# Reordering the per-group step schedule of the DLRM tower and pacing the row gathers on the gram rounds

A Trainium2 kernel in raw Bass, reviewed for correctness before it was run.

## The reference

~~~python
import numpy as np
import jax
import jax.numpy as jnp
def _softmax(x, axis=-1):
    return jax.nn.softmax(x, axis=axis)
def _gelu(x):
    return jax.nn.gelu(x, approximate=True)
def _silu(x):
    return jax.nn.silu(x)
def _sigmoid(x):
    return jax.nn.sigmoid(x)
def _layernorm(x, axis=-1, eps=1e-05):
    m = jnp.mean(x, axis=axis, keepdims=True)
    v = jnp.var(x, axis=axis, keepdims=True)
    return (x - m) / jnp.sqrt(v + eps)
def _scatter_add(tgt, idx, src, axis=0):
    return tgt.at[idx].add(src)
def _segment_sum(src, seg, n):
    return jax.ops.segment_sum(src, seg, n)
kernel_name = 'mk_dlrm_tower_d1_rec_r8_f29b60'
def setup_inputs(seed: int=0):
    np.random.seed(seed)
    _w = jnp.asarray
    def _rec_inputs():
        import jax
        import jax.numpy as jnp
        _tk = jax.random.key(seed)
        ids = jnp.stack([jax.random.randint(jax.random.fold_in(_tk, 200 + f), (2048,), 0, v, jnp.int32) for f, v in enumerate([1000, 125000, 12500, 1250, 12500, 1000, 1250, 1000, 1000, 1000, 12500, 1000, 1250, 1250, 1250, 1000, 1000, 12500, 1250, 1250, 1000, 1000, 1250, 1000, 1250, 12500])], axis=1)
        tbl_0 = 0.05 * jax.random.normal(jax.random.fold_in(_tk, 500 + 0), (1000, 128), jnp.float32)
        tbl_1 = 0.05 * jax.random.normal(jax.random.fold_in(_tk, 500 + 1), (125000, 128), jnp.float32)
        tbl_2 = 0.05 * jax.random.normal(jax.random.fold_in(_tk, 500 + 2), (12500, 128), jnp.float32)
        tbl_3 = 0.05 * jax.random.normal(jax.random.fold_in(_tk, 500 + 3), (1250, 128), jnp.float32)
        tbl_4 = 0.05 * jax.random.normal(jax.random.fold_in(_tk, 500 + 4), (12500, 128), jnp.float32)
        tbl_5 = 0.05 * jax.random.normal(jax.random.fold_in(_tk, 500 + 5), (1000, 128), jnp.float32)
        tbl_6 = 0.05 * jax.random.normal(jax.random.fold_in(_tk, 500 + 6), (1250, 128), jnp.float32)
        tbl_7 = 0.05 * jax.random.normal(jax.random.fold_in(_tk, 500 + 7), (1000, 128), jnp.float32)
        tbl_8 = 0.05 * jax.random.normal(jax.random.fold_in(_tk, 500 + 8), (1000, 128), jnp.float32)
        tbl_9 = 0.05 * jax.random.normal(jax.random.fold_in(_tk, 500 + 9), (1000, 128), jnp.float32)
        tbl_10 = 0.05 * jax.random.normal(jax.random.fold_in(_tk, 500 + 10), (12500, 128), jnp.float32)
        tbl_11 = 0.05 * jax.random.normal(jax.random.fold_in(_tk, 500 + 11), (1000, 128), jnp.float32)
        tbl_12 = 0.05 * jax.random.normal(jax.random.fold_in(_tk, 500 + 12), (1250, 128), jnp.float32)
        tbl_13 = 0.05 * jax.random.normal(jax.random.fold_in(_tk, 500 + 13), (1250, 128), jnp.float32)
        tbl_14 = 0.05 * jax.random.normal(jax.random.fold_in(_tk, 500 + 14), (1250, 128), jnp.float32)
        tbl_15 = 0.05 * jax.random.normal(jax.random.fold_in(_tk, 500 + 15), (1000, 128), jnp.float32)
        tbl_16 = 0.05 * jax.random.normal(jax.random.fold_in(_tk, 500 + 16), (1000, 128), jnp.float32)
        tbl_17 = 0.05 * jax.random.normal(jax.random.fold_in(_tk, 500 + 17), (12500, 128), jnp.float32)
        tbl_18 = 0.05 * jax.random.normal(jax.random.fold_in(_tk, 500 + 18), (1250, 128), jnp.float32)
        tbl_19 = 0.05 * jax.random.normal(jax.random.fold_in(_tk, 500 + 19), (1250, 128), jnp.float32)
        tbl_20 = 0.05 * jax.random.normal(jax.random.fold_in(_tk, 500 + 20), (1000, 128), jnp.float32)
        tbl_21 = 0.05 * jax.random.normal(jax.random.fold_in(_tk, 500 + 21), (1000, 128), jnp.float32)
        tbl_22 = 0.05 * jax.random.normal(jax.random.fold_in(_tk, 500 + 22), (1250, 128), jnp.float32)
        tbl_23 = 0.05 * jax.random.normal(jax.random.fold_in(_tk, 500 + 23), (1000, 128), jnp.float32)
        tbl_24 = 0.05 * jax.random.normal(jax.random.fold_in(_tk, 500 + 24), (1250, 128), jnp.float32)
        tbl_25 = 0.05 * jax.random.normal(jax.random.fold_in(_tk, 500 + 25), (12500, 128), jnp.float32)
        _rk = jax.random.fold_in(_tk, 7)
        r_dense_features = -0.000520686 + 1.00062 * jax.random.normal(jax.random.fold_in(_rk, 101), (2048, 128), jnp.float32)
        W_top1 = 0.0405887 * jax.random.normal(jax.random.fold_in(_tk, 801), (607, 512), jnp.float32)
        W_top2 = 0.0441942 * jax.random.normal(jax.random.fold_in(_tk, 802), (512, 256), jnp.float32)
        W_top3 = 0.0625 * jax.random.normal(jax.random.fold_in(_tk, 803), (256, 1), jnp.float32)
        b_top1 = jnp.zeros((512,), jnp.float32)
        b_top2 = jnp.zeros((256,), jnp.float32)
        return (r_dense_features, ids, tbl_0, tbl_1, tbl_2, tbl_3, tbl_4, tbl_5, tbl_6, tbl_7, tbl_8, tbl_9, tbl_10, tbl_11, tbl_12, tbl_13, tbl_14, tbl_15, tbl_16, tbl_17, tbl_18, tbl_19, tbl_20, tbl_21, tbl_22, tbl_23, tbl_24, tbl_25, W_top1, b_top1, W_top2, b_top2, W_top3)
    r_dense_features, ids, tbl_0, tbl_1, tbl_2, tbl_3, tbl_4, tbl_5, tbl_6, tbl_7, tbl_8, tbl_9, tbl_10, tbl_11, tbl_12, tbl_13, tbl_14, tbl_15, tbl_16, tbl_17, tbl_18, tbl_19, tbl_20, tbl_21, tbl_22, tbl_23, tbl_24, tbl_25, W_top1, b_top1, W_top2, b_top2, W_top3 = _rec_inputs()
    def _L0_rec_setup():
        import jax, jax.numpy as jnp
        import numpy as np
        F = 26
        N = F + 1
        _TRIU_I, _TRIU_J = np.triu_indices(N, k=1)
        key = jax.random.key(seed)
        k1, k2 = jax.random.split(key)
        B, D = (2048, 128)
        dense_features = jax.random.normal(k1, (B, D), dtype=jnp.float32)
        sparse_features = jax.random.normal(k2, (B, F, D), dtype=jnp.float32)
        return {'dense_features': dense_features, 'sparse_features': sparse_features}
    _L0_rec_all = _L0_rec_setup()
    _L0_rec_in = {k: v for k, v in _L0_rec_all.items() if k in ()}
    del _L0_rec_all
    return {'r_dense_features': r_dense_features, 'ids': ids, 'tbl_0': tbl_0, 'tbl_1': tbl_1, 'tbl_2': tbl_2, 'tbl_3': tbl_3, 'tbl_4': tbl_4, 'tbl_5': tbl_5, 'tbl_6': tbl_6, 'tbl_7': tbl_7, 'tbl_8': tbl_8, 'tbl_9': tbl_9, 'tbl_10': tbl_10, 'tbl_11': tbl_11, 'tbl_12': tbl_12, 'tbl_13': tbl_13, 'tbl_14': tbl_14, 'tbl_15': tbl_15, 'tbl_16': tbl_16, 'tbl_17': tbl_17, 'tbl_18': tbl_18, 'tbl_19': tbl_19, 'tbl_20': tbl_20, 'tbl_21': tbl_21, 'tbl_22': tbl_22, 'tbl_23': tbl_23, 'tbl_24': tbl_24, 'tbl_25': tbl_25, 'W_top1': W_top1, 'b_top1': b_top1, 'W_top2': W_top2, 'b_top2': b_top2, 'W_top3': W_top3}
def reference(r_dense_features, ids, tbl_0, tbl_1, tbl_2, tbl_3, tbl_4, tbl_5, tbl_6, tbl_7, tbl_8, tbl_9, tbl_10, tbl_11, tbl_12, tbl_13, tbl_14, tbl_15, tbl_16, tbl_17, tbl_18, tbl_19, tbl_20, tbl_21, tbl_22, tbl_23, tbl_24, tbl_25, W_top1, b_top1, W_top2, b_top2, W_top3):
    import jax
    import jax.numpy as jnp
    def _L0_rec_ref(dense_features, sparse_features):
        import jax, jax.numpy as jnp
        import numpy as np
        F = 26
        N = F + 1
        _TRIU_I, _TRIU_J = np.triu_indices(N, k=1)
        combined = jnp.concatenate([dense_features[:, None, :], sparse_features], axis=1)
        interactions = jnp.einsum('bnd,bmd->bnm', combined, combined)
        interactions_flat = interactions[:, _TRIU_I, _TRIU_J]
        return jnp.concatenate([dense_features, interactions_flat], axis=1)
    e = jnp.stack([tbl_0[ids[:, 0]], tbl_1[ids[:, 1]], tbl_2[ids[:, 2]], tbl_3[ids[:, 3]], tbl_4[ids[:, 4]], tbl_5[ids[:, 5]], tbl_6[ids[:, 6]], tbl_7[ids[:, 7]], tbl_8[ids[:, 8]], tbl_9[ids[:, 9]], tbl_10[ids[:, 10]], tbl_11[ids[:, 11]], tbl_12[ids[:, 12]], tbl_13[ids[:, 13]], tbl_14[ids[:, 14]], tbl_15[ids[:, 15]], tbl_16[ids[:, 16]], tbl_17[ids[:, 17]], tbl_18[ids[:, 18]], tbl_19[ids[:, 19]], tbl_20[ids[:, 20]], tbl_21[ids[:, 21]], tbl_22[ids[:, 22]], tbl_23[ids[:, 23]], tbl_24[ids[:, 24]], tbl_25[ids[:, 25]]], axis=1)
    z = _L0_rec_ref(r_dense_features, e)
    z = z.reshape(z.shape[0], -1)
    h = jnp.concatenate([z, r_dense_features], axis=1)
    h = jnp.maximum(h @ W_top1 + b_top1, 0.0)
    h = jnp.maximum(h @ W_top2 + b_top2, 0.0)
    y = h @ W_top3
    return y
_drawn_inputs = setup_inputs
def setup_inputs(seed=0):
    import zlib
    import numpy as np
    out = dict(_drawn_inputs(seed))
    spreads = {'b_top1': (0.0, 0.1), 'b_top2': (0.0, 0.1)}
    factors = {}
    for name, (base, spread) in spreads.items():
        noise = np.random.default_rng([zlib.crc32(name.encode()), seed]).standard_normal(out[name].shape)
        drawn = base * np.exp(spread * noise) if base else spread * noise
        out[name] = jnp.asarray(drawn.astype(out[name].dtype))
    for name, factor in factors.items():
        out[name] = (out[name] * factor).astype(out[name].dtype)
    return out
~~~

## The kernel before

This version passed the check below.

~~~python
from contextlib import ExitStack
import numpy as np
import concourse.bass as bass
from concourse import mybir
F32 = mybir.dt.float32
F32R = mybir.dt.float32r
F16 = mybir.dt.float16
I32 = mybir.dt.int32
ALU = mybir.AluOpType
ACT = mybir.ActivationFunctionType
P = 128
TABLES = 26
N = TABLES + 1
B = 2048
HOT_ROWS = 1000
HOT = 8
ROWS = [1000, 125000, 12500, 1250, 12500, 1000, 1250, 1000, 1000, 1000, 12500, 1000, 1250, 1250, 1250, 1000, 1000,
        12500, 1250, 1250, 1000, 1000, 1250, 1000, 1250, 12500]
HOT_TABLES = [f for f in range(TABLES) if ROWS[f] == HOT_ROWS][:HOT]
GATHERED_TABLES = [f for f in range(TABLES) if f not in HOT_TABLES]
GATHERED = len(GATHERED_TABLES)
FEATURES = [0] + [1 + f for f in GATHERED_TABLES + HOT_TABLES]
HOT_FEATURE = 1 + GATHERED
HOT_P = 125
HOT_STEPS = HOT_ROWS // HOT_P
HALF_STEPS = HOT_STEPS // 2
LOOKUPS = 2 * HOT
TILE_COUNT = B // P
GROUP = 256
GROUPS = B // GROUP
TILES = GROUP // P
SLOTS = 2 * TILES
RAW_PLACES = TILES * N // HOT_STEPS
HALF = N // 2
UNITS = HALF + 1
CHUNKS = 3
UNIT_P = UNITS * N // CHUNKS
H1, H2 = 512, 256
H1_CHUNKS, H2_CHUNKS = H1 // P, H2 // P
BLOCK = 4
TILE_BLOCKS = P // BLOCK
GROUP_BLOCKS = GROUP // BLOCK
ROUND_BLOCKS = 16
TILE_ROUNDS = TILE_BLOCKS // ROUND_BLOCKS
ROUNDS = TILES * TILE_ROUNDS
PER_BANK = 4
TILE_BANKS = -(-HOT_FEATURE // PER_BANK)
TRANSPOSE_USES = TILES * TILE_BANKS
MLP_USES = H1_CHUNKS + H2_CHUNKS + 1
STEPS = [
    "B0 G0 H0 H1 Q0 G1 H2 Q1 H3 S0 Q2 H4 Q3 H5 W0 M0 H6 W1 M1 Q4 M2 H7 W2 M3".split(),
    "G0 H8 M4 H9 Q0 M5 H10 Q1 H11 M6 H12 Q2 H13 W3 Q3 H14 W4 Q4 H15 G1".split(),
]
LAST_STEPS = [
    "G0 Q0 G1 Q1 S0 Q2 M0 Q3 M1 Q4".split(),
    "G0 G1 M2 M3 M4 M5 M6".split(),
]
FIRST_STEPS = "H0 H1 H2 Q0 H3 H4 H5 Q1 H6 H7 H8 Q2 H9 H10 H11 Q3 H12 H13 Q4 H14 H15".split()
def dlrm_tower(nc, dense, ids, hot_ids, row_numbers, tables, w1_dense, w1_again, w1_units, b1, w2, b2, w3, identity, late_rows, bounce, y):
    ctx = ExitStack()
    with ctx:
        def sb(name, shape, dtype):
            return ctx.enter_context(nc.sbuf_tensor(name, shape, dtype))
        def ps(name, shape):
            return ctx.enter_context(nc.psum_tensor(name, shape, F32))
        def sem(name):
            return ctx.enter_context(nc.semaphore(name))
        identity_sb = sb("identity_sb", [P, P], F32)
        late_sb = sb("late_sb", [P, HALF], I32)
        w1d_sb = sb("w1d_sb", [P, H1], F32)
        w1u_hi = sb("w1u_hi", [UNIT_P, CHUNKS, H1], F32R)
        w1u_lo = sb("w1u_lo", [UNIT_P, CHUNKS, H1], F32R)
        w2_hi = sb("w2_hi", [P, H1_CHUNKS, H2], F32R)
        w2_lo = sb("w2_lo", [P, H1_CHUNKS, H2], F32R)
        w3_sb = sb("w3_sb", [P, H2_CHUNKS], F32)
        b1_sb = sb("b1_sb", [P, H1_CHUNKS], F32)
        b2_sb = sb("b2_sb", [P, H2_CHUNKS], F32)
        ids_sb = sb("ids_sb", [P, SLOTS, TABLES], I32)
        rows = sb("rows", [P, TILES, HOT_FEATURE, P], F32)
        hot_ids_sb = sb("hot_ids_sb", [P, B], F16)
        selector = sb("selector", [P, HOT], F16)
        row_numbers_sb = sb("row_numbers_sb", [HOT_P, HOT_STEPS], F32)
        table_hi = sb("table_hi", [HOT_P, HOT, HOT_STEPS, P], F32R)
        table_lo = sb("table_lo", [HOT_P, HOT, HOT_STEPS, P], F32R)
        one_hot = sb("one_hot", [HOT_P, 2, HALF_STEPS, GROUP], F32R)
        embed_t = sb("embed_t", [P, SLOTS, P, N], F32)
        units = sb("units", [P, 2, UNITS, GROUP_BLOCKS], F32)
        packed_hi = sb("packed_hi", [UNIT_P, BLOCK, CHUNKS, GROUP_BLOCKS], F32R)
        packed_lo = sb("packed_lo", [UNIT_P, BLOCK, CHUNKS, GROUP_BLOCKS], F32R)
        hidden1_hi = sb("hidden1_hi", [P, H1_CHUNKS, GROUP], F32R)
        hidden1_lo = sb("hidden1_lo", [P, H1_CHUNKS, GROUP], F32R)
        scratch = sb("scratch", [P, 4, GROUP], F32)
        y_sb = sb("y_sb", [P, TILE_COUNT], F32)
        def by_chunk(at):
            return at.rearrange("p (s c q) -> p s c q", s=BLOCK, c=CHUNKS)
        packed_raw = by_chunk(scratch[0:UNIT_P, 0:CHUNKS, :].rearrange("p c b -> p (c b)"))
        hidden1_raw = scratch[:, 0:2, :]
        last_packed_raw = by_chunk(rows[0:UNIT_P, 0, 0:2 * CHUNKS, :].rearrange("p c d -> p (c d)"))
        hidden2 = scratch[:, 2:4, :]
        y_rows = scratch[0:TILE_COUNT, 0, 0:P]
        place = embed_t[0:HOT_P, TILES:SLOTS].rearrange("p t b f -> p (t b f)")
        raw_tables = []
        for k in range(HOT):
            at = k % RAW_PLACES * HOT_STEPS * P
            raw_tables.append(place[:, at:at + HOT_STEPS * P].rearrange("p (j d) -> p j d", d=P))
        landing = [scratch[:, 0:2, :].rearrange("p c b -> p (c b)"), scratch[:, 2:4, :].rearrange("p c b -> p (c b)"),
                   units[:, 1].rearrange("p k q -> p (k q)")[:, 0:H1]]
        w1a_sb = landing[2]
        transpose_ps = ps("transpose_ps", [P, 2, PER_BANK, P])
        gram_ps = ps("gram_ps", [P, 2, 512])
        hot_ids_ps = ps("hot_ids_ps", [P, 512])
        hot_ps = ps("hot_ps", [P, 512])
        mlp_ps = ps("mlp_ps", [P, 2, 512])
        weights_loaded = sem("weights_loaded")
        pieces_loaded = sem("pieces_loaded")
        const_loaded = sem("const_loaded")
        late_loaded = sem("late_loaded")
        ids_loaded = [sem(f"ids_loaded{i}") for i in range(SLOTS)]
        gathered = [[sem(f"gathered{i}_{u}") for u in range(TILE_BANKS)] for i in range(TILES)]
        dense_loaded = [sem(f"dense_loaded{i}") for i in range(TILES)]
        raw_loaded = [sem(f"raw_loaded{k}") for k in range(HOT)]
        hi_split = sem("hi_split")
        lo_split = sem("lo_split")
        hot_ids_zeroed = sem("hot_ids_zeroed")
        hot_ids_loaded = sem("hot_ids_loaded")
        selector_ready = sem("selector_ready")
        hot_ids_ready = sem("hot_ids_ready")
        one_hot_ready = sem("one_hot_ready")
        hot_ready = sem("hot_ready")
        hot_copied = sem("hot_copied")
        banks_zeroed = sem("banks_zeroed")
        weights_hi = sem("weights_hi")
        weights_lo = sem("weights_lo")
        w1_summed = sem("w1_summed")
        transposed = sem("transposed")
        embed_copied = sem("embed_copied")
        gram_ready = sem("gram_ready")
        late_copied = sem("late_copied")
        early_copied = sem("early_copied")
        units_stored = sem("units_stored")
        units_packed = sem("units_packed")
        units_hi = sem("units_hi")
        units_lo = sem("units_lo")
        hidden1_split = sem("hidden1_split")
        mlp_ready = sem("mlp_ready")
        mlp_copied = sem("mlp_copied")
        y_stored = sem("y_stored")
        pieces = [(landing[c][0:UNIT_P], w1u_hi[:, c, :], w1u_lo[:, c, :]) for c in range(CHUNKS)]
        pieces.append((scratch[:, :, :], w2_hi[:, :, :], w2_lo[:, :, :]))
        def features(u):
            return range(PER_BANK * u, min(HOT_FEATURE, PER_BANK * (u + 1)))
        def gathers(u):
            return [f for f in features(u) if f > 0]
        def gram_slot(i, first, last):
            return gram_ps[:, i % 2, 0:ROUND_BLOCKS * N].rearrange("p (q m) -> p q m", m=N)[:, :, first:last]
        def unit_slot(buf, r, first, last):
            return units[:, buf, first:last, r * ROUND_BLOCKS:(r + 1) * ROUND_BLOCKS].rearrange("p k q -> p q k")
        block = ctx.enter_context(nc.Block())
        @block.sync
        def _(sp):
            def load_ids(t, slot):
                sp.dma_start(ids_sb[:, slot, :], ids[bass.ds(t * P, P), :]).then_inc(ids_loaded[slot], 16)
            def load_dense(t, t2):
                sp.dma_start(rows[:, t2, 0, :], dense[bass.ds(t * P, P), :]).then_inc(dense_loaded[t2], 16)
            def load_hot_table(k):
                if k >= RAW_PLACES:
                    sp.wait_ge(lo_split, k - RAW_PLACES + 1)
                sp.dma_start(raw_tables[k], tables[HOT_TABLES[k]].rearrange("(p j) d -> p j d", p=HOT_P)).then_inc(
                    raw_loaded[k], 16)
            def pack(g, buf, landing):
                sp.wait_ge(early_copied, ROUNDS * (g + 1))
                sp.dma_start(bounce, units[:, buf].rearrange("p k q -> p (k q)")).then_inc(units_stored, 16)
                sp.wait_ge(units_stored, 16 * (g + 1))
                by_row = bounce.rearrange("(s n) x -> s (n x)", s=BLOCK)[:, 0:N * UNITS * GROUP_BLOCKS]
                sp.dma_start(landing.rearrange("p s c q -> p s (c q)"),
                             by_row.rearrange("s (p x) -> p s x", p=UNIT_P)).then_inc(units_packed, 16)
            def group(g, buf, loads=(True, True), last_weights=False, landing=packed_raw):
                for t2 in range(TILES):
                    if loads[0]:
                        sp.wait_ge(transposed, TRANSPOSE_USES * g + TILE_BANKS * (t2 + 1))
                        load_dense(TILES * (g + 1) + t2, t2)
                    if loads[1]:
                        load_ids(TILES * (g + 2) + t2, buf * TILES + t2)
                if last_weights:
                    sp.wait_ge(weights_lo, CHUNKS)
                    sp.dma_start(scratch[:, :, :], w2.rearrange("(c p) h -> p c h", p=P)).then_inc(weights_loaded, 16)
                    sp.dma_start(w1a_sb, w1_again).then_inc(weights_loaded, 16)
                    sp.wait_ge(weights_lo, len(pieces))
                pack(g, buf, landing)
            load_ids(0, 0)
            sp.dma_start(identity_sb[:, :], identity).then_inc(const_loaded, 16)
            sp.dma_start(row_numbers_sb[:, :], row_numbers).then_inc(const_loaded, 16)
            load_hot_table(0)
            load_hot_table(1)
            for slot in range(1, SLOTS):
                load_ids(slot, slot)
            for t2 in range(TILES):
                load_dense(t2, t2)
            sp.dma_start(late_sb[:, :], late_rows).then_inc(late_loaded, 16)
            for k in range(2, min(HOT, RAW_PLACES)):
                load_hot_table(k)
            for c in range(CHUNKS):
                sp.dma_start(pieces[c][0], w1_units.rearrange("(p c) h -> c p h", c=CHUNKS)[c]).then_inc(pieces_loaded, 16)
            sp.dma_start(w1d_sb[:, :], w1_dense).then_inc(weights_loaded, 16)
            sp.dma_start(b1_sb[:, :], b1).then_inc(weights_loaded, 16)
            sp.dma_start(b2_sb[:, :], b2).then_inc(weights_loaded, 16)
            sp.dma_start(w3_sb[:, :], w3).then_inc(weights_loaded, 16)
            for k in range(RAW_PLACES, HOT):
                load_hot_table(k)
            group(0, 0, last_weights=True)
            group(1, 1)
            for i in range(1, GROUPS // 2 - 1):
                group(2 * i, 0)
                group(2 * i + 1, 1)
            group(GROUPS - 2, 0, loads=(True, False))
            sp.wait_ge(units_packed, 16 * (GROUPS - 1))
            group(GROUPS - 1, 1, loads=(False, False), landing=last_packed_raw)
            sp.wait_ge(mlp_copied, MLP_USES * GROUPS + 2)
            sp.dma_start(y.rearrange("(t p) c -> t (p c)", p=P), y_rows).then_inc(y_stored, 16)
            sp.wait_ge(y_stored, 16)
        @block.gpsimd
        def _(pool):
            def gather(i, slot, first):
                t2 = slot % TILES
                pool.wait_ge(ids_loaded[slot], 16 * (i + 1))
                for u in range(TILE_BANKS):
                    if not first:
                        pool.wait_ge(transposed, TILE_BANKS * (SLOTS * i + slot - TILES) + u + 1)
                    for f in gathers(u):
                        table = GATHERED_TABLES[f - 1]
                        nc.gpsimd.indirect_dma_start(
                            rows[:, t2, f, :], None, tables[table],
                            bass.IndirectOffsetOnAxis(ids_sb[:, slot, table:table + 1], 0)).then_inc(gathered[t2][u], 16)
            pool.wait_ge(hot_ids_zeroed, 1)
            nc.gpsimd.dma_start(hot_ids_sb[0:HOT, :], hot_ids).then_inc(hot_ids_loaded, 16)
            for slot in range(SLOTS):
                gather(0, slot, slot < TILES)
            for i in range(1, TILE_COUNT // SLOTS):
                for slot in range(SLOTS):
                    gather(i, slot, False)
        def next_tile(g, buf, t2):
            return (g, buf, 1) if t2 == 0 else (g + 1, 1 - buf, 0)
        @block.scalar
        def _(act):
            def embed_copy(g, buf, t2, u):
                use = t2 * TILE_BANKS + u
                act.wait_ge(transposed, TRANSPOSE_USES * g + use + 1)
                f = features(u)
                out = embed_t[:, buf * TILES + t2, :, f[0]:f[-1] + 1].rearrange("p b n -> p n b")
                nc.scalar.copy(out, transpose_ps[:, use % 2, 0:len(f), :]).then_inc(embed_copied, 1)
            def mlp_copy(g, buf, m):
                act.wait_ge(mlp_ready, MLP_USES * g + m + 1)
                src = mlp_ps[:, m % 2, 0:GROUP]
                if m < H1_CHUNKS:
                    if m >= 2:
                        act.wait_ge(hidden1_split, H1_CHUNKS * g + m - 1)
                    nc.scalar.activation(hidden1_raw[:, m % 2, :], src, ACT.Relu, bias=b1_sb[:, m:m + 1])
                    nc.scalar.activation(hidden1_hi[:, m, :], src, ACT.Relu, bias=b1_sb[:, m:m + 1]).then_inc(mlp_copied, 1)
                elif m < H1_CHUNKS + H2_CHUNKS:
                    c = m - H1_CHUNKS
                    nc.scalar.activation(hidden2[:, c, :].rearrange("p (q s) -> p s q", s=BLOCK),
                                         src.rearrange("p (s q) -> p s q", s=BLOCK),
                                         ACT.Relu, bias=b2_sb[:, c:c + 1]).then_inc(mlp_copied, 1)
                else:
                    nc.scalar.copy(y_sb[:, bass.ds(g * TILES, TILES)], src[:, 0:TILES]).then_inc(mlp_copied, 1)
            def units_upper(g, landing=packed_raw):
                act.wait_ge(units_packed, 16 * (g + 1))
                nc.scalar.copy(packed_hi[:, :, :, :], landing).then_inc(units_hi, 1)
            def late_columns(g, buf, r):
                act.wait_ge(gram_ready, ROUNDS * g + r + 1)
                nc.scalar.copy(unit_slot(buf, r, 0, UNITS), gram_slot(r, HALF, N)).then_inc(late_copied, 1)
            def hot_copy(g, k, buf):
                act.wait_ge(hot_ready, LOOKUPS * g + 2 * (k + 1))
                out = embed_t[:, buf * TILES:(buf + 1) * TILES, :, HOT_FEATURE + k]
                nc.scalar.copy(out, hot_ps[:, 0:GROUP].rearrange("p (t b) -> p t b", t=TILES)).then_inc(hot_copied, 1)
            def group(g, buf, steps, mlp_before=True):
                for t2 in range(TILES):
                    for step, n in [(x[0], int(x[1:])) for x in steps[t2]]:
                        if step == "G":
                            late_columns(g, buf, t2 * TILE_ROUNDS + n)
                        elif step == "Q":
                            embed_copy(*next_tile(g, buf, t2), n)
                        elif step == "H" and n % 2 == 1:
                            hot_copy(g + 1, n // 2, 1 - buf)
                        elif step == "S" and mlp_before:
                            units_upper(g - 1)
                        elif step == "M" and mlp_before:
                            mlp_copy(g - 1, 1 - buf, n)
                        elif step == "W" and not mlp_before and n < len(pieces):
                            weights_upper(n)
            act.sem_inc(mlp_copied, 1)
            def split_hi(k):
                act.wait_ge(raw_loaded[k], 16)
                nc.scalar.copy(table_hi[:, k], raw_tables[k]).then_inc(hi_split, 1)
            def weights_upper(n):
                if n < CHUNKS:
                    act.wait_ge(pieces_loaded, 16 * CHUNKS)
                else:
                    act.wait_ge(weights_loaded, 16 * 6)
                loaded, hi, _ = pieces[n]
                nc.scalar.copy(hi, loaded).then_inc(weights_hi, 1)
            split_hi(0)
            for step, n in [(x[0], int(x[1:])) for x in FIRST_STEPS]:
                if step == "H" and n % 2 == 0 and n // 2 + 1 < HOT:
                    split_hi(n // 2 + 1)
                elif step == "H" and n % 2 == 1:
                    hot_copy(0, n // 2, 0)
                elif step == "Q":
                    embed_copy(0, 0, 0, n)
            group(0, 0, STEPS, False)
            for i in range(GROUPS // 2 - 1):
                group(2 * i + 1, 1, STEPS)
                group(2 * i + 2, 0, STEPS)
            group(GROUPS - 1, 1, LAST_STEPS)
            units_upper(GROUPS - 1, last_packed_raw)
            for m in range(MLP_USES):
                mlp_copy(GROUPS - 1, 1, m)
            act.wait_ge(mlp_ready, MLP_USES * GROUPS + 1)
            nc.scalar.copy(y_rows, mlp_ps[0:TILE_COUNT, 1, 0:P]).then_inc(mlp_copied, 1)
        @block.vector
        def _(dve):
            def early_columns(g, buf, r):
                dve.wait_ge(late_copied, ROUNDS * g + r + 1)
                rows_taken = late_sb[:, None, :].to_broadcast([P, ROUND_BLOCKS, HALF])
                nc.vector.copy_predicated(unit_slot(buf, r, 1, UNITS), rows_taken, gram_slot(r, 0, HALF)).then_inc(
                    early_copied, 1)
            def make_one_hot(g, n, first=False):
                k, half = n // 2, n % 2
                if not first:
                    dve.wait_ge(hot_ready, LOOKUPS * g + n - 1)
                if half == 0:
                    dve.wait_ge(hot_ids_ready, HOT * g + k + 1)
                steps = slice(half * HALF_STEPS, (half + 1) * HALF_STEPS)
                ids_over = hot_ids_ps[0:HOT_P, None, 0:GROUP].to_broadcast([HOT_P, HALF_STEPS, GROUP])
                numbers_over = row_numbers_sb[:, steps, None].to_broadcast([HOT_P, HALF_STEPS, GROUP])
                nc.vector.tensor_tensor(one_hot[:, half], ids_over, numbers_over, ALU.is_equal).then_inc(one_hot_ready, 1)
            def lower(whole, hi, lo):
                return nc.vector.tensor_tensor(lo, whole, hi.bitcast(F32), ALU.subtract)
            def split_lo(k):
                dve.wait_ge(hi_split, k + 1)
                lower(raw_tables[k], table_hi[:, k], table_lo[:, k]).then_inc(lo_split, 1)
            def units_lower(g, landing=packed_raw):
                dve.wait_ge(units_hi, g + 1)
                lower(landing, packed_hi[:, :, :, :], packed_lo[:, :, :, :]).then_inc(units_lo, 1)
            def hidden1_lower(g, m):
                dve.wait_ge(mlp_copied, MLP_USES * g + m + 2)
                lower(hidden1_raw[:, m % 2, :], hidden1_hi[:, m, :], hidden1_lo[:, m, :]).then_inc(hidden1_split, 1)
            def group(g, buf, steps, mlp_before=True):
                for t2 in range(TILES):
                    for step, n in [(x[0], int(x[1:])) for x in steps[t2]]:
                        if step == "G":
                            early_columns(g, buf, t2 * TILE_ROUNDS + n)
                        elif step == "B":
                            make_one_hot(g + 1, 0)
                            make_one_hot(g + 1, 1)
                        elif step == "H" and n + 2 < LOOKUPS:
                            make_one_hot(g + 1, n + 2)
                        elif step == "S" and mlp_before:
                            units_lower(g - 1)
                        elif step == "M" and mlp_before and n < H1_CHUNKS:
                            hidden1_lower(g - 1, n)
                        elif step == "W" and not mlp_before and n < len(pieces):
                            dve.wait_ge(weights_hi, n + 1)
                            lower(*pieces[n]).then_inc(weights_lo, 1)
                        elif step == "W" and not mlp_before and n == len(pieces):
                            dve.wait_ge(weights_loaded, 16 * 6)
                            nc.vector.tensor_tensor(w1d_sb[:, :], w1d_sb[:, :], w1a_sb, ALU.add).then_inc(w1_summed, 1)
            nc.vector.memset(hot_ids_sb[:, :], 0.0).then_inc(hot_ids_zeroed, 1)
            nc.vector.memset(gram_ps[:, :, :], 0.0).then_inc(banks_zeroed, 1)
            dve.wait_ge(const_loaded, 16 * 2)
            nc.vector.tensor_copy(selector[:, :], identity_sb[:, 0:HOT]).then_inc(selector_ready, 1)
            make_one_hot(0, 0, first=True)
            split_lo(0)
            make_one_hot(0, 1, first=True)
            for step, n in [(x[0], int(x[1:])) for x in FIRST_STEPS]:
                if step == "H" and n % 2 == 0 and n // 2 + 1 < HOT:
                    split_lo(n // 2 + 1)
                if step == "H" and n + 2 < LOOKUPS:
                    make_one_hot(0, n + 2)
            dve.wait_ge(late_loaded, 16)
            group(0, 0, STEPS, False)
            for i in range(GROUPS // 2 - 1):
                group(2 * i + 1, 1, STEPS)
                group(2 * i + 2, 0, STEPS)
            group(GROUPS - 1, 1, LAST_STEPS)
            units_lower(GROUPS - 1, last_packed_raw)
            for m in range(H1_CHUNKS):
                hidden1_lower(GROUPS - 1, m)
        @block.tensor
        def _(pe):
            def transposes(g, buf, t2, u, first=False):
                use = t2 * TILE_BANKS + u
                if u == 0:
                    pe.wait_ge(dense_loaded[t2], 16 * (g + 1))
                pe.wait_ge(gathered[t2][u], 16 * len(gathers(u)) * (g + 1))
                if not (first and use < 2):
                    pe.wait_ge(embed_copied, TRANSPOSE_USES * g + use - 1)
                for i, f in enumerate(features(u)):
                    last = nc.tensor.transpose(transpose_ps[:, use % 2, i, :], rows[:, t2, f, :], identity_sb[:, :])
                last.then_inc(transposed, 1)
            def broadcast_ids(g, k):
                nc.tensor.matmul(hot_ids_ps[0:HOT_P, 0:GROUP], selector[:, k:k + 1].to_broadcast([P, HOT_P]),
                                 hot_ids_sb[:, bass.ds(g * GROUP, GROUP)],
                                 start=True, stop=True).then_inc(hot_ids_ready, 1)
            def look_up(g, n, first=False):
                k, half = n // 2, n % 2
                pe.wait_ge(one_hot_ready, LOOKUPS * g + n + 1)
                if half == 0 and first:
                    pe.wait_ge(lo_split, k + 1)
                if half == 0 and not (first and k == 0):
                    pe.wait_ge(hot_copied, HOT * g + k)
                for j in range(HALF_STEPS):
                    step = half * HALF_STEPS + j
                    for table in (table_hi, table_lo):
                        last = nc.tensor.matmul(hot_ps[:, 0:GROUP], table[:, k, step, :], one_hot[:, half, j, :],
                                                start=(step == 0 and table is table_hi),
                                                stop=(step == HOT_STEPS - 1 and table is table_lo))
                last.then_inc(hot_ready, 1)
                if half == 0 and k + 1 < HOT:
                    pe.wait_ge(one_hot_ready, LOOKUPS * g + n + 2)
                    broadcast_ids(g, k + 1)
            def gram(g, buf, t2, n, first):
                r = t2 * TILE_ROUNDS + n
                if n == 0:
                    done = (t2 + 1) * TILE_BANKS
                    pe.wait_ge(embed_copied, TRANSPOSE_USES * g + done)
                    pe.wait_ge(hot_copied, HOT * (g + 1))
                if not (first and r < 2):
                    pe.wait_ge(early_copied, ROUNDS * g + r - 1)
                slot = buf * TILES + t2
                for q in range(ROUND_BLOCKS):
                    for s in range(BLOCK):
                        b = (n * ROUND_BLOCKS + q) * BLOCK + s
                        last = nc.tensor.matmul(gram_ps[32 * s:32 * s + N, r % 2, q * N:(q + 1) * N],
                                                embed_t[:, slot, b, :], embed_t[:, slot, b, :], start=True, stop=True)
                last.then_inc(gram_ready, 1)
            def dense_columns(buf):
                whole = embed_t[:, buf * TILES:(buf + 1) * TILES, :, 0]
                return whole.rearrange("p t (q s) -> p s t q", s=BLOCK)
            def three_products(out, w, x, start, stop):
                nc.tensor.matmul(out, w[0], x[0], start=start, stop=False)
                nc.tensor.matmul(out, w[0], x[1], start=False, stop=False)
                return nc.tensor.matmul(out, w[1], x[0], start=False, stop=stop)
            def mlp(g, buf, m):
                out = mlp_ps[:, m % 2, 0:GROUP]
                need = H1_CHUNKS + H2_CHUNKS if m == H1_CHUNKS + H2_CHUNKS else max(m - 1, 0)
                pe.wait_ge(mlp_copied, MLP_USES * g + need + 1)
                if m < H1_CHUNKS:
                    h = slice(m * P, (m + 1) * P)
                    nc.tensor.matmul(out, w1d_sb[:, h], dense_columns(buf), start=True, stop=False)
                    if m == 0:
                        pe.wait_ge(units_lo, g + 1)
                    for c in range(CHUNKS):
                        last = three_products(out, (w1u_hi[:, c, h], w1u_lo[:, c, h]),
                                              (packed_hi[:, :, c, :], packed_lo[:, :, c, :]), False, c == CHUNKS - 1)
                elif m < H1_CHUNKS + H2_CHUNKS:
                    h = slice((m - H1_CHUNKS) * P, (m - H1_CHUNKS + 1) * P)
                    for c in range(H1_CHUNKS):
                        if m == H1_CHUNKS:
                            pe.wait_ge(hidden1_split, H1_CHUNKS * g + c + 1)
                        last = three_products(out, (w2_hi[:, c, h], w2_lo[:, c, h]),
                                              (hidden1_hi[:, c, :], hidden1_lo[:, c, :]), c == 0, c == H1_CHUNKS - 1)
                else:
                    for t in range(TILES):
                        for c in range(H2_CHUNKS):
                            last = nc.tensor.matmul(out[:, t:t + 1], hidden2[:, c, t * P:(t + 1) * P], w3_sb[:, c:c + 1],
                                                    start=(c == 0), stop=(c == H2_CHUNKS - 1))
                last.then_inc(mlp_ready, 1)
            def group(g, buf, steps, first=False):
                for t2 in range(TILES):
                    for step, n in [(x[0], int(x[1:])) for x in steps[t2]]:
                        if step == "G":
                            gram(g, buf, t2, n, first)
                        elif step == "Q":
                            transposes(*next_tile(g, buf, t2), n)
                        elif step == "B":
                            broadcast_ids(g + 1, 0)
                        elif step == "H":
                            look_up(g + 1, n)
                        elif step == "M" and not first:
                            mlp(g - 1, 1 - buf, n)
            pe.wait_ge(const_loaded, 16 * 2)
            pe.wait_ge(selector_ready, 1)
            pe.wait_ge(hot_ids_loaded, 16)
            broadcast_ids(0, 0)
            for step, n in [(x[0], int(x[1:])) for x in FIRST_STEPS]:
                if step == "H":
                    look_up(0, n, first=True)
                else:
                    transposes(0, 0, 0, n, first=True)
            pe.wait_ge(banks_zeroed, 1)
            group(0, 0, STEPS, first=True)
            pe.wait_ge(w1_summed, 1)
            pe.wait_ge(weights_loaded, 16 * 6)
            pe.wait_ge(weights_lo, len(pieces))
            for i in range(GROUPS // 2 - 1):
                group(2 * i + 1, 1, STEPS)
                group(2 * i + 2, 0, STEPS)
            group(GROUPS - 1, 1, LAST_STEPS)
            for m in range(MLP_USES):
                mlp(GROUPS - 1, 1, m)
            pe.wait_ge(mlp_copied, MLP_USES * GROUPS + 1)
            nc.tensor.transpose(mlp_ps[0:TILE_COUNT, 1, 0:P], y_sb[:, :], identity_sb[:, :]).then_inc(mlp_ready, 1)
def unit_rows():
    def pair(i, j):
        i, j = min(i, j), max(i, j)
        return P + i * N - i * (i + 1) // 2 + (j - i - 1)
    seen, rows = set(), -np.ones((N, UNITS), int)
    for k in range(UNITS):
        for n in range(N):
            m = k - 1 if k and k <= n < k + HALF else HALF + k
            row = pair(FEATURES[n], FEATURES[m]) if n != m else -1
            if row not in seen | {-1}:
                seen.add(row)
                rows[n, k] = row
    assert len(seen) == N * (N - 1) // 2
    return rows.reshape(-1)
def by_partition(x):
    return np.ascontiguousarray(x.reshape(-1, P).T)
def kernel(**inputs):
    import concourse.bacc as bacc
    from concourse.bass_utils import run_bass_kernel_spmd
    a = {name: np.asarray(x) for name, x in inputs.items()}
    pairs = P + N * (N - 1) // 2
    w1 = a["W_top1"]
    where = unit_rows()
    w1_units = np.zeros((UNITS * N, H1), w1.dtype)
    w1_units[where >= 0] = w1[where[where >= 0]]
    late = np.zeros((BLOCK, 32, HALF), np.int32)
    for k in range(1, UNITS):
        late[:, k:k + HALF, k - 1] = 1
    given = {
        "dense": a["r_dense_features"], "ids": a["ids"], "hot_ids": np.ascontiguousarray(a["ids"].T[HOT_TABLES]),
        "row_numbers": np.arange(HOT_ROWS, dtype=np.float32).reshape(HOT_P, HOT_STEPS),
        **{f"table{f}": a[f"tbl_{f}"] for f in range(TABLES)},
        "w1_dense": np.ascontiguousarray(w1[0:P]), "w1_again": np.ascontiguousarray(w1[pairs:]), "w1_units": w1_units,
        "b1": by_partition(a["b_top1"]), "w2": a["W_top2"], "b2": by_partition(a["b_top2"]), "w3": by_partition(a["W_top3"]),
        "identity": np.eye(P, dtype=np.float32), "late_rows": late.reshape(P, HALF),
    }
    nc = bacc.Bacc("TRN2", target_bir_lowering=False, num_devices=1)
    aps = {n: nc.dram_tensor(n, x.shape, mybir.dt.from_np(x.dtype), kind="ExternalInput").ap() for n, x in given.items()}
    y = nc.dram_tensor("y", (B, 1), F32, kind="ExternalOutput").ap()
    bounce = nc.dram_tensor("bounce", (P, UNITS * GROUP_BLOCKS), F32, kind="Internal").ap()
    tables = [aps.pop(f"table{f}") for f in range(TABLES)]
    dlrm_tower(nc, tables=tables, bounce=bounce, y=y, **aps)
    result = run_bass_kernel_spmd(nc, [given], core_ids=[0])
    return result.results[0]["y"]
~~~

## The change

The change interleaves the step lists so that gram rounds, table look-ups, transposes and MLP stages share the tensor engine more evenly. The second gram round of each tile now runs soon after the first, so its columns are evacuated, packed and bounced through DRAM earlier and are ready when the next group asks for them. MLP stages move forward of the late transposes. A gate at `GATE_BANK` holds the later indirect gathers of a tile until the previous tile's gram rounds have finished, which spreads the gather traffic.

~~~diff
--- before.py
+++ after.py
@@ -45,16 +45,17 @@
 ROUNDS = TILES * TILE_ROUNDS
 PER_BANK = 4
 TILE_BANKS = -(-HOT_FEATURE // PER_BANK)
 TRANSPOSE_USES = TILES * TILE_BANKS
+GATE_BANK = 2
 MLP_USES = H1_CHUNKS + H2_CHUNKS + 1
 STEPS = [
-    "B0 G0 H0 H1 Q0 G1 H2 Q1 H3 S0 Q2 H4 Q3 H5 W0 M0 H6 W1 M1 Q4 M2 H7 W2 M3".split(),
-    "G0 H8 M4 H9 Q0 M5 H10 Q1 H11 M6 H12 Q2 H13 W3 Q3 H14 W4 Q4 H15 G1".split(),
+    "B0 G0 H0 Q0 G1 H1 H2 Q1 H3 S0 Q2 H4 W0 M0 H5 W1 M1 Q3 M2 H6 W2 M3 Q4 H7".split(),
+    "G0 H8 Q0 G1 M4 H9 M5 H10 Q1 H11 M6 H12 Q2 H13 W3 H14 Q3 W4 Q4 H15".split(),
 ]
 LAST_STEPS = [
-    "G0 Q0 G1 Q1 S0 Q2 M0 Q3 M1 Q4".split(),
-    "G0 G1 M2 M3 M4 M5 M6".split(),
+    "G0 Q0 G1 Q1 S0 Q2 M0 M1 Q3 M2 M3 Q4".split(),
+    "G0 G1 M4 M5 M6".split(),
 ]
 FIRST_STEPS = "H0 H1 H2 Q0 H3 H4 H5 Q1 H6 H7 H8 Q2 H9 H10 H11 Q3 H12 H13 Q4 H14 H15".split()
 def dlrm_tower(nc, dense, ids, hot_ids, row_numbers, tables, w1_dense, w1_again, w1_units, b1, w2, b2, w3, identity, late_rows, bounce, y):
     ctx = ExitStack()
@@ -225,8 +226,10 @@
                 pool.wait_ge(ids_loaded[slot], 16 * (i + 1))
                 for u in range(TILE_BANKS):
                     if not first:
                         pool.wait_ge(transposed, TILE_BANKS * (SLOTS * i + slot - TILES) + u + 1)
+                    if u == GATE_BANK and not first:
+                        pool.wait_ge(gram_ready, TILE_ROUNDS * (SLOTS * i + slot))
                     for f in gathers(u):
                         table = GATHERED_TABLES[f - 1]
                         nc.gpsimd.indirect_dma_start(
                             rows[:, t2, f, :], None, tables[table],
~~~

## The check

The check is the build for the chip, then a run in the instruction-level simulator with its race detector on. The run must end, and the outputs must be finite and agree with the reference within bounds. The ways it can end:

A. it passes
B. a data race: two accesses to the same memory (SBUF, PSUM or DRAM) that nothing orders, a PSUM bank conflict among them
C. a semaphore race: a wait that different increments can meet, or an increment or clear that is not ordered with a wait and can change what the wait sees
D. deadlock or hang: instructions wait on each other for ever, whether the build finds the cycle, the simulator stops, or the run times out
E. NaN or inf turns up in an output or on the way
F. wrong values: finite, but they differ from the reference by more than the check allows
G. a read of memory that was never written or still holds another tile's data, or an access out of bounds
H. the build refuses the kernel: no space, an operand or instruction that the hardware rules do not allow, or a check of the builder such as low-precision accumulation
I. the chip stops the program with an error

## The review, before the run

**Gather gate.** For tile T = `SLOTS * i + slot`, Pool waits for `gram_ready` ≥ 2T before bank 2. That value means both gram rounds of tiles 0 to T−1 are done. The tensor engine needs bank 2 of T at `Q2` of tile T−1, and every new list has `G1` before `Q2`. `Q0` and `Q1` use banks 0 and 1, which are issued before the gate. Tiles 0 and 1 are ungated. Tile 15 needs 30, which the last group reaches at its first `G1`. Only the tensor engine increments `gram_ready`, in order. No cycle and no semaphore ambiguity.

**Step order across engines.** All compute engines walk the same lists.
- `G1` of tile 1 (r = 3) needs `early_copied` ≥ 4g+2, met by tile 0's rounds.
- `G0` of tile 1 needs `embed_copied` ≥ 10g+10, met by `Q4`, which still sits in tile 0.
- The look-up chain `B0 H0 … H15` keeps its order.
- The `hidden1_split` and `mlp_copied` counts keep the order M0 to M6.
- Group 0's weight steps keep order, and SP still waits for `weights_lo` before `pack(0, …)`.

**embed_t.** `mlp(g-1)` reads column 0 of the other buffer in M0–M3, all in tile 0. `embed_copy(g+1, …, 0)` overwrites it from `Q0` of tile 1, behind a later tensor instruction. Safe.

**units and bounce.** `units_upper` waits on `units_packed` before a buffer is rewritten two groups later. The next store to `bounce` follows the previous landing through `units_hi` and DVE order. Safe.

**PSUM.** The waits on `gram_ps`, `mlp_ps`, `transpose_ps`, `hot_ps` and `hot_ids_ps` are unchanged and count rounds, so the reordering leaves them intact.

**scratch: least trust.** Three of the views that share this tensor matter here:
- `packed_raw` is `scratch[0:UNIT_P, 0:CHUNKS, :]`, places 0–2.
- `hidden1_raw` is places 0–1.
- `hidden2 = scratch[:, 2:4, :]` is places 2–3.

`packed_raw` and `hidden2[:, 0, :]` therefore overlap on partitions 0–125 of place 2. The landing writes all 4·3·64 = 768 floats per partition, so place 2 is covered.

`pack(g)` starts on `sp.wait_ge(early_copied, ROUNDS * (g + 1))`, that is, after round r = 3 of group g. It stores to `bounce`, waits for `units_stored`, and issues the landing DMA. SP makes no wait on `mlp_copied` or `mlp_ready` here.

In the old list `G1` was the last step of tile 1, after `M6`. Round 3 on the tensor engine then implied that the `hidden2` reads of `mlp(g-1)` were over. That position was the only protection.

The new tile 1 list reads `G0 H8 Q0 G1 M4 H9 M5 H10 Q1 H11 M6`. At g = 1, `early_copied` reaches 8 before M4 of `mlp(0)` has run. The landing DMA is then unordered against two accesses:
- ScalarE's M4 write to `hidden2[:, 0]`;
- the tensor engine's M6 read of `hidden2[:, c, …]` with c = 0.

The next ordering point is `units_upper(g)` in the following group, too late. SP's earlier waits on `transposed` reach only tile 0's `Q4`. M5 writes place 3, outside the landing. `hidden1_raw` remains safe because DVE finishes `hidden1_lower` M3 before its r = 3 copy.

The last group is spared because it lands in `last_packed_raw`; there `G1` already preceded later MLP steps. Groups 1 to 6 have no such alternative landing.

The timing is not benign either. The Trainium skill page "DMA: Bandwidth & Descriptors" puts a fixed cost near 2 µs on each DMA. Two chained DMAs put the landing several microseconds after `G1`, while M4 to M6 span two MLP stages and three look-ups. If only values were compared, hidden activations could be overwritten.

**Other checks.** Shapes, dtypes and operands are untouched, so the build should accept the kernel. No new uninitialised reads appear.

A 4%, B 88%, C 1%, D 2%, E 0.5%, F 3%, G 0.5%, H 0.5%, I 0.5%.

Forecast: B

## The result

The version failed with a data race.

~~~text
RaceCondition: Single-core race (core 0)
WRITE(scratch) without proper synchronization with prior op WRITE(scratch) which is Activation instruction #71, but this WRITE is only synchronized with Activation instructions through #70. The current op is SDMA packets on HWDGE queue of SP (qSPDynamicHW) engines 0,1,2,3,4,5,6,7,8,9,10,11,12,13 (#37 on engine 0).
Prior Instruction I-1268 : ACT Activation wait:S[mlp_ready]>=5 out=[dt.float32@scratch_set+512:[[1024, 128], [1, 4], [4, 64]]] in=[dt.float32@mlp_ps_set:[[1024, 128], [1, 256]], dt.float32@b2_sb_set:[[2, 128], [1, 1]], 1, 0] func=ActivationFunctionType.Relu  update:S[mlp_copied]++1
Current Instruction I-101 :  SP DMACopy wait:S[units_stored]>=32 out=[dt.float32@scratch_set:[[1024, 126], [192, 4], [1, 192]]] in=[dt.float32@bounce_set:[[192, 126], [28672, 4], [1, 192]]] queue=qSPDynamicHW mode=Copy oob_is_err=True cce_op=AluOpType.bypass single_packet=False ant_dge_precooked=True  update:S[units_packed]+=16
~~~

## The repair

A later version passed the same check. Against the failing version:

~~~diff
--- before.py
+++ after.py
@@ -91,13 +91,13 @@
         hidden1_hi = sb("hidden1_hi", [P, H1_CHUNKS, GROUP], F32R)
         hidden1_lo = sb("hidden1_lo", [P, H1_CHUNKS, GROUP], F32R)
         scratch = sb("scratch", [P, 4, GROUP], F32)
+        hidden2 = sb("hidden2", [P, H2_CHUNKS, GROUP], F32)
         y_sb = sb("y_sb", [P, TILE_COUNT], F32)
         def by_chunk(at):
             return at.rearrange("p (s c q) -> p s c q", s=BLOCK, c=CHUNKS)
         packed_raw = by_chunk(scratch[0:UNIT_P, 0:CHUNKS, :].rearrange("p c b -> p (c b)"))
         hidden1_raw = scratch[:, 0:2, :]
         last_packed_raw = by_chunk(rows[0:UNIT_P, 0, 0:2 * CHUNKS, :].rearrange("p c d -> p (c d)"))
-        hidden2 = scratch[:, 2:4, :]
         y_rows = scratch[0:TILE_COUNT, 0, 0:P]
         place = embed_t[0:HOT_P, TILES:SLOTS].rearrange("p t b f -> p (t b f)")
         raw_tables = []
~~~

## Which parts matter

Each of these was run through the same check:

- only the part of the repair at lines 94 to 94 (from `y_sb = sb("y_sb", [P, TILE_COUNT], F32)`) of the failing version: failed with a data race, as before

## Why

**The fault.** One SBUF tensor, `scratch`, carries several views, and two of them collide. The lines are `packed_raw = by_chunk(scratch[0:UNIT_P, 0:CHUNKS, :]...)` and `hidden2 = scratch[:, 2:4, :]`. The landing DMA writes elements 0 to 767 of each row on partitions 0 to 125, which the message shows as `[[1024, 126], [192, 4], [1, 192]]`. `hidden2[:, 0]` is elements 512 to 767, which the message shows as `scratch_set+512`. They overlap on those 256 elements.

**The order of events.** `pack` starts on `sp.wait_ge(early_copied, ROUNDS * (g + 1))`, stores to `bounce`, waits for `units_stored`, then issues the landing. Nothing in it waits on the MLP. Before the change, tile 1's list ended in `G1`, after `M4`, `M5` and `M6`. The fourth round's columns therefore came after the MLP copies of the preceding group. The change moves `G1` to `G0 H8 Q0 G1 M4`, and that indirect order is gone.

**The message, by numbers.** `units_stored]>=32` is 16 * (g + 1) with g = 1. `mlp_ready]>=5` is MLP_USES * 0 + 4 + 1, so the prior write is M4 of group 0's MLP. ScalarE runs it during group 1.

ScalarE's instructions can be counted from 1:
- The prologue has 8 `split_hi`, 8 `hot_copy` and 5 `embed_copy`, which is 21.
- Group 0 has 14 in tile 0 and 12 in tile 1, which gives 47.
- Group 1, tile 0 has 2 gram copies, 5 embed copies, 4 hot copies, one `units_upper` and 8 for M0 to M3, which gives 67.
- Group 1, tile 1 continues with `G0` at 68, `Q0` at 69, `G1` at 70 and `M4` at 71.

The latest ScalarE instruction that the landing is ordered after is the one it knows through `late_copied` and then `early_copied`, which is #70. The racing write is #71, the very next instruction. By the code, the same overlap recurs in groups 2 to 6. The last group lands in `last_packed_raw` instead.

The tensor engine's M6 read of `hidden2[:, 0]` is unordered with the landing in the same way. The message reports one conflict.

**The repair.** It has two lines. `hidden2 = sb("hidden2", [P, H2_CHUNKS, GROUP], F32)` gives the second hidden layer its own 2 KiB per partition. The deleted line `hidden2 = scratch[:, 2:4, :]` had made it a view of `scratch`.

The part run decides which matters. With only the new allocation added, the race remained, because the old line further down rebinds the name to `scratch`. Both lines are needed. Deleting the alias alone leaves `hidden2` undefined; that was not run.

This is a cure and does not merely silence the detector. The landing and `hidden2` no longer share bytes, so the order between those two no longer matters. `hidden1_raw` still lies under the landing, and it stays ordered. VectorE runs `hidden1_lower` for M3 in tile 0, ahead of the fourth-round copy that raises `early_copied`.

**Unrelated lines.** The repair leaves the `GATE_BANK` wait, the new tile 0 list and `LAST_STEPS` as they were, and the whole then passed. None of them needed changing.

**Not settled.** The message calls the M4 write the prior one in its run. Nothing printed shows whether the values would have come out wrong, or which of the two writes lands first on a chip. Another possible cure would make SP wait, before the landing, until `mlp_copied` has counted M6 of the preceding group, so that the tensor engine's read is covered too; not run.

## On a chip

Yes, it could do harm: if the landing comes between M4 and M6, part of `hidden2` is replaced by interaction data, and if it comes before M4, M4 overwrites part of the next group's packed input; nothing shown here names an error that would report either. This rests on the code and on the Trainium skill page "Trainium Architecture — The Big Picture", which says engines run in parallel and are ordered only by semaphores. How often it would strike is not shown.

## The review in hindsight

The review was right, down to the group and the step. The deciding move was to list three views of `scratch`, find that place 2 belongs to both `packed_raw` and `hidden2`, and then ask what orders `pack` against the MLP. It saw that "That position was the only protection", meaning `G1` at the end of tile 1's list, and that the new list removes it. The tool then named M4 of group 0 against the landing of group 1, which is the first of the two accesses the review listed.

Two statements go further than the code supports. "`early_copied` reaches 8 before M4 of `mlp(0)` has run" states an order that does not exist: VectorE's copy follows ScalarE's `G1` and may overlap M4 or finish on either side of it. "The timing is not benign either" rests on a general DMA cost from a skill page and a count of steps, and no timing of this kernel is printed. Neither was needed for the forecast, since a missing order is enough for the race.

## What to carry to other kernels

When a step is moved in a schedule, look for memory whose views were kept apart only by that step's old position, and name the semaphore that orders each pair of accesses in the new one. A wait on one engine's counter, taken alone, covers another engine only as far as the first engine had waited for it, directly or through a chain of other engines' waits, before raising that counter; here the racing write was the very next instruction. When a repair gives a shared view its own storage, check that no later line binds the name back to the old tensor, because adding the allocation alone left the race in place.
